# A change to a kernel

A Trainium2 kernel in raw Bass. Each change is traced through the code before it is run; then its result is given, and at the end why.

## The inputs

The reference program's inputs, by name, type and shape:

~~~text
L0_attn_x: float32 [1, 2048, 256]
L0_attn_Wqkv: float32 [256, 768]
L0_attn_Wlr: float32 [256, 12]
L0_attn_Wm: float32 [256, 4]
L0_attn_bm: float32 [4]
L0_attn_Ws: float32 [256, 4]
L0_attn_bs: float32 [4]
L0_attn_Wo: float32 [256, 256]
L0_attn_w0: float32 [4, 64, 64]
L0_attn_w1: float32 [4, 64, 64]
L0_attn_w2: float32 [4, 64, 64]
L0_attn_o_norm_g: float32 [64]
L0_attn_qk_scale: float32 [256, 2]
L0_attn_qk_offset: float32 [256, 2]
L0_ffn_gate_w: float32 [32, 256]
L0_ffn_gate_bias: float32 [32]
L0_ffn_fc1_w: float32 [128, 256]
L0_ffn_fc2_w: float32 [256, 128]
L0_ffn_w1: float32 [32, 128, 128]
L0_ffn_w2: float32 [32, 128, 128]
L0_ffn_shared_up_w: float32 [512, 256]
L0_ffn_shared_down_w: float32 [256, 512]
~~~

## The kernel

This version passes the check below. Parts that the changes do not touch are left out, as marked.

~~~python
import math
from contextlib import ExitStack
import concourse.bass as bass
from concourse import mybir
ALU = mybir.AluOpType
ACT = mybir.ActivationFunctionType
F32 = mybir.dt.float32
I32 = mybir.dt.int32
U32 = mybir.dt.uint32
AX_X = mybir.AxisListType.X
P = 128
D = 256
KT = D // P
HD = 64
NH = 4
G = 2
AHD = 128
NAH = D // AHD
E = 32
NG = 4
EPG = E // NG
SH = 512
SC = SH // P
EU = 4
ROW = P + EPG
RING = 3
# ... lines 27 to 35 stand in the diff
ATT_SCALE = AHD ** -0.5
ROUTED_SCALE = 2.5
NEG = -1e30
TAKEN = -2e30
NS = [(4.0848, -6.8946, 2.927), (3.9505, -6.3029, 2.6377), (3.7418, -5.5913, 2.3037),
      (2.8769, -3.1427, 1.2046), (2.8366, -3.0525, 1.2012)]
NI = len(NS)
LR, MOM, SCL, GATE, SMALL = 0, 12, 16, 20, 52
class Expect:
    def __init__(self, eng, sem, name, first=1, step=1):
        self.eng, self.sem, self.step, self.due = eng, sem, step, first
    def wait(self, skip=0):
        self.eng.wait_ge(self.sem, self.due)
        self.due += self.step + skip
def tiles_of(n):
    return [0] if n == 0 else [t for t in (2 * n - 1, 2 * n) if t < 16]
def build(nc, x, wall_d, rows_d, wo, fast_d, affine_d, fc1T, fc2T, e1T, e2T, upT, downT, ident_d, fixed_d, out):
    T = x.shape[0]
    NT = T // P
    LAST = NT - 1
    NL = NT // 2 + 1
    NJ = 2 * NT + NG - 1
    UNITS = NJ * HALVES
    SORT_STEP, SCAT_STEP = 1, 2
    xs_d = nc.dram_tensor("sorted_rows", [NJ * P, ROW], F32)
    cw_d = nc.dram_tensor("tile_weights", [NJ, P * EPG], F32)
    y_d = nc.dram_tensor("sorted_out", [NJ * P, P], F32)
    with ExitStack() as ctx:
        def sb(name, shape, dtype=F32):
            return ctx.enter_context(nc.sbuf_tensor(name, shape, dtype))
        def bank(name):
            return ctx.enter_context(nc.psum_tensor(name, [P, 512], F32))
        def sem(name):
            return ctx.enter_context(nc.semaphore(name))
        wall = sb("wall", [P, KT, 3 * D + SMALL])
        wo_s = sb("wo_s", [P, KT, D])
        gf_s = sb("gf_s", [P, KT, P + E])
        fc2_s = sb("fc2_s", [P, D])
        up_s = sb("up_s", [P, KT, SH])
        down_s = sb("down_s", [P, SC, D])
        e1_s = [sb(f"e1_s{b}", [P, EPG, P]) for b in range(RING)]
        e2_s = [sb(f"e2_s{b}", [P, EPG, P]) for b in range(RING)]
        xs = [sb(f"xs{b}", [P, ROW]) for b in range(RING)]
# ... lines 79 to 170 left out
        before = sb("before", [P, P])
# ... lines 172 to 221 left out
        e_qkn, e_mm, e_mmc = (sem(n) for n in ("qkn_ready", "mom_summed", "mom_mean"))
        e_pnv, e_pnqk, e_vT, e_qkT = (sem(n) for n in ("v_turned", "qkn_turned", "vT_ready", "qkT_ready"))
        e_lt, e_ex, e_ln, e_lr, e_kl = (sem(n) for n in ("lr_steps", "lr_exp", "lr_ln", "lr_ready", "kl_ready"))
        e_k, e_kc, e_kd, e_ku, e_dgr = (per_group(n) for n in ("k_side", "k_copied", "k_steps", "k_u", "dgba"))
        e_dw, e_G, e_s3, e_ssb, e_sst, e_pw, e_x = (per_group(n) for n in ("dw", "G", "s3", "ssb", "sst", "pw", "X"))
        e_t, e_xt, e_am = (per_group(n) for n in ("turn", "XT", "Am"))
        e_prod, e_mp = (per_group(n) for n in ("product", "Mp"))
        e_up, e_rn, e_wn, e_bd, e_wt, e_WT = (per_group(n) for n in ("upd", "rn", "Wn", "W1BD", "wt", "WT"))
        e_qs, e_gsig, e_gt1, e_gh, e_qo, e_to = (sem(n) for n in ("q_side", "gate_sig", "gt1", "gh", "q_out", "to_copied"))
        e_msq, e_rms, e_tf, e_ttt = (sem(n) for n in ("ms", "rms", "ttt_steps", "ttt_ready"))
        e_at, e_aT, e_win, e_as, e_sm, e_nb, e_pr = (sem(n) for n in ("raw_turned", "aT", "window", "scores", "masked", "negmax", "probs"))
        e_ap, e_prT, e_av, e_at2, e_comb, e_ct, e_combT = (sem(n) for n in ("probs_turned", "prT", "att_pv", "att_steps", "comb", "comb_turned", "combT"))
        e_mask = sem("mask_ready")
        e_rt, e_gl, e_scores, e_pre = (sem(n) for n in ("route_steps", "logits", "gate_scores", "gate_products"))
        e_jrow = sem("jrow")
        e_zeroed, e_scat = sem("rows_zeroed"), sem("rows_scattered")
        e_tile, e_rows, e_gate = ([sem(f"{n}{b}") for b in range(RING)] for n in (
            "tile_weights_in", "tile_rows_in", "gate_rows"))
        e_xst, e_xsT, e_h, e_hs, e_hw, e_y, e_yo = (sem(n) for n in (
            "rows_turned", "xsT_ready", "h", "h_relu_sq", "h_weighted", "y", "y_copied"))
        e_ysto = [sem(f"y_stored{b}") for b in range(2)]
        e_gat = [sem(f"y_gathered{t}") for t in range(4)]
        e_ys, e_yt, e_yT, e_f2, e_fin = (sem(n) for n in ("y_sum", "y_turned", "yT", "fc2_done", "fin_ready"))
        e_lr_steps, e_nmx = sem("lr_sum_steps"), sem("max_ready")
        e_sd = sem("shared_added")
        e_out, e_ot = (sem(n) for n in ("out_mm", "out_ready"))
        NCONST, NLATER, NFFN = 2, 3, 5
        def turned(t):
            return 1 if t == 0 else 2 + (t - 1) // 2
        SLOTS = sorted([(s, "shared", q) for q, s in enumerate(SHARED)] + [(FIRST + n, "rows", n) for n in range(UNITS)])
        at_slot = {s: (u, kind, n) for u, (s, kind, n) in enumerate(SLOTS)}
        def h_unit(i, k):
            return at_slot.get(PER * i + k, (None, None, None))
        def y_unit(i, k):
            return at_slot.get(PER * i + k - 2, (None, None, None))
        def turn_tile(i, k):
            n = PER * i + k - FIRST - 2
            j = 0 if n == -2 else (n + 3) // 2 if n >= -1 and n % 2 else NJ
            return j if j < NJ else None
        def shared_before(s):
            return sum(q + 2 <= s for q in SHARED)
        def turns_before(s):
            return sum(turn_tile(0, k) is not None for k in range(s))
# ... lines 265 to 271 stand in the diff
        block = ctx.enter_context(nc.Block())
        @block.sync
        def _(sp):
            xv = x.rearrange("(t p) d -> p t d", p=P)
            sp.dma_start(x_all[:, 0, :], x[0:P, :]).then_inc(e_x0, 16)
            sp.dma_start(ident[:, :], ident_d[:, :]).then_inc(e_ident, 16)
            for dst, src in ((wall[:, :, :], wall_d[:, :, :]),
                             (rows[:, :], rows_d.partition_broadcast(P))):
                sp.dma_start(dst, src).then_inc(e_const, 16)
            sp.dma_start(x_all[:, 1:5, :], xv[:, 1:5, :]).then_inc(e_x1, 16)
            for dst, src in ((fixed[:, :, :], fixed_d[:, :, :]), (affine[:, :, :], affine_d[:, :, :]),
                             (wo_s[:, :, :], wo.rearrange("(k p) n -> p k n", p=P))):
                sp.dma_start(dst, src).then_inc(e_later, 16)
            sp.dma_start(x_all[:, 5:NT, :], xv[:, 5:NT, :]).then_inc(e_x2, 16)
            sp.wait_ge(e_init, 2)
            blank = xs_d.rearrange("(a b) c -> a (b c)", a=P)
            width = NJ * ROW // 5
            for n in range(5):
                sp.dma_start(blank[:, n * width:(n + 1) * width], zero).then_inc(e_zeroed, 16)
            def load(j):
                b = j % RING
                if j >= RING:
                    sp.wait_ge(e_y, at_slot[FIRST + HALVES * (j - RING + 1) - 1][0] + 1)
                else:
                    sp.wait_ge(e_rt, RT_OWNERS)
                    sp.wait_ge(e_zeroed, 16 * 5)
                first = sp.value_load(owner_i[0:1, j:j + 1], min_val=0, max_val=E - EPG)
                sp.dma_start(e1_s[b][:, :, :], e1T[:, bass.ds(first, EPG), :]).then_inc(e_tile[b], 16)
                sp.dma_start(e2_s[b][:, :, :], e2T[:, bass.ds(first, EPG), :]).then_inc(e_tile[b], 16)
            def gather_rows(j):
                b = j % RING
                if j == 0:
                    sp.wait_ge(e_scat, 16 * 2 * NT)
                sp.dma_start(xs[b][:, :], xs_d[j * P:(j + 1) * P, :]).then_inc(e_rows[b], 16)
            def spread(j):
                b, n = j % RING, j // RING
                sp.wait_ge(e_rows[b], 16 * (n + 1))
                sp.dma_start(cw_d[j, :].rearrange("(p e) -> p e", p=P), xs[b][:, P:ROW]).then_inc(e_gate[b], 16)
                sp.wait_ge(e_gate[b], 32 * n + 16)
                sp.dma_start(cwb[b][:, :], cw_d[j, :].partition_broadcast(P)).then_inc(e_gate[b], 16)
            def keep(j):
                sp.wait_ge(e_yo, j + 1)
                sp.dma_start(y_d[j * P:(j + 1) * P, :], yo[j % 2][:, :]).then_inc(e_ysto[j % 2], 16)
# ... lines 315 to 333 left out
        def _(pool):
# ... lines 335 to 343 left out
            def scatter(n):
                t, j = n // 2, n % 2
                if n == 0:
                    pool.wait_ge(e_rt, RT_ALL)
# ... lines 348 to 396 left out
            def body(i, last):
# ... lines 398 to 408 left out
                fill = {3: [lambda: rms_pow(i), lambda: move(i, "output norm", 6)],
                        9: [lambda: prep_n8(m), lambda: move(i, "key norm", 6)],
                        16: [lambda: window(m)], 17: [lambda: prep_kl(m)]}
                if first:
                    fill[13] = [restore_mask]
                    for n, st in ((5, 1), (6, 4), (7, 6), (8, 8)):
                        fill[st] = fill.get(st, []) + [lambda n=n: prep_rstd(n)]
                for st in range(4 * NI):
                    for f in fill.get(st, []):
# ... lines 418 to 442 left out
        def _(act):
# ... lines 444 to 474 left out
            def prep_qk(m):
                act.wait_ge(e_pqa, m + 1)
                act.wait_ge(e_at, m)
                act.wait_ge(e_slv, m)
                a(sig[:, 0:2 * D], M0[:, :], ACT.Sigmoid)
                a(raw[:, 0:2 * D], M0[:, :], ACT.Copy).then_inc(e_rawqk, 1)
            def prep_v(m):
                act.wait_ge(e_pqb, m + 1)
                act.wait_ge(e_win, 2 * m)
                a(sig[:, 2 * D:3 * D], M1[:, 0:D], ACT.Sigmoid)
                a(raw[:, 2 * D:3 * D], M1[:, 0:D], ACT.Copy).then_inc(e_rawv, 1)
            def prep_small(m):
                act.wait_ge(e_z, m + 1)
                act.wait_ge(e_ttt, m)
                a(sgs[:, :], z[:, MOM:GATE], ACT.Sigmoid).then_inc(e_sgs, 1)
# ... lines 490 to 527 left out
            def q_out(i):
                act.wait_ge(e_qo, i + 1)
                a(to[:, :], M1[:, 0:D], ACT.Copy)
                a(tsq[:, :], M1[:, 0:D], ACT.Square).then_inc(e_to, 1)
# ... lines 532 to 541 left out
            def h_sq(i, k):
                u, kind, n = h_unit(i, k)
                if u is None:
                    return
                flat = hb[u % RING][:, :, :].rearrange("p s t -> p (s t)")
                act.wait_ge(e_hs, 2 * u + 1)
                a(flat, flat, ACT.Square).then_inc(e_hs, 1)
# ... lines 549 to 571 left out
            def y_slot(i, k):
                y_side(i, k)
                extra(i, k, 0)
            def h_first(i, k):
                h_relu(i, k)
                extra(i, k, 1)
            def h_slot(i, k):
                h_first(i, k)
                h_sq(i, k)
            def probs(i):
                act.wait_ge(e_nb, i + 1)
                for h in range(NAH):
                    ins = a(pr[:, h].rearrange("p w k -> p (w k)"), sm[:, h].rearrange("p w k -> p (w k)"), ACT.Exp,
                            bias=r2[:, 1, h:h + 1], scale=ATT_SCALE, accum_out=r2[:, 2, h:h + 1])
                ins.then_inc(e_pr, 1)
            def probs_T(i):
                act.wait_ge(e_ap, i + 1)
                a(prT[:, :, :, :].rearrange("p h w k -> p (h w k)"), M1[:, :], ACT.Copy).then_inc(e_prT, 1)
            def comb_T(i):
                act.wait_ge(e_ct, i + 1)
                a(combT[:, :, :].rearrange("p h k -> p (h k)"), M1[:, 0:D], ACT.Copy).then_inc(e_combT, 1)
            def last_yT(n):
                act.wait_ge(e_yt, n + 1)
                a(yT[:, :, :].rearrange("p n c -> p (n c)"), HB[:, 0:2 * P], ACT.Copy).then_inc(e_yT, 1)
            def body(i, last):
                if last:
                    gate_sig(i)
                    last_yT(5)
                    act.preload_act_table_set("natural_log_exp_and_others")
                    q_out(i)
                    last_yT(6)
                    probs(i)
                    probs_T(i)
                    last_yT(7)
                    comb_T(i)
                    return
                m = i + 1
                k_side(i, 0)
                k_side(i, 1)
                gate_sig(i)
                if i:
                    h_sq(i - 1, PER - 1)
                y_slot(i, 0)
                h_slot(i, 0)
                def to_exp():
                    act.preload_act_table_set("natural_log_exp_and_others")
                def to_sigmoid():
# ... lines 619 to 626 stand in the diff
                        15: [lambda: lr_ln(m), lambda: probs_T(i)], 16: [lambda: h_sq(i, 5)], 17: [to_sigmoid]}
                if i == SORT_STEP:
                    fill[0].append(gate_scores)
                if i == LAST - 1:
                    for n, st in ((0, 4), (1, 8), (2, 12), (3, 16)):
                        fill[st] = fill.get(st, []) + [lambda n=n: last_yT(n)]
                for st in range(4 * NI):
                    if st == 0:
                        for g in range(G):
                            xt(i, g, st // 4)
                    if st % 4 == 3:
                        for g in range(G):
                            ns_x(i, g, st // 4)
                    for f in fill.get(st, []):
                        f()
                y_slot(i, 6)
                comb_T(i)
                h_slot(i, 6)
                y_slot(i, 7)
                if i == LAST - 1:
                    last_yT(4)
                for g in range(G):
                    w_T(m, g)
                h_first(i, 7)
            act.preload_act_table_set("sigmoid_and_others")
            act.wait_ge(e_init, 2)
            ln_xnT(0)
            prep_qk(0)
            prep_v(0)
            prep_small(0)
            prep_sq8(0)
            for g in range(G):
                w_T(0, g)
            prep_vT(0)
            act.preload_act_table_set("natural_log_exp_and_others")
            lr_exp(0)
            prep_qkT(0)
            lr_ln(0)
            act.preload_act_table_set("sigmoid_and_others")
            ln_apply(1)
            body(0, False)
            for i in range(1, LAST):
                body(i, False)
            body(LAST, True)
        @block.tensor
        def _(pe):
# ... lines 673 to 701 left out
            def prefixes():
                pe.wait_ge(e_rt, RT_SELECTED)
                pe.wait_ge(e_gl, NT // 2)
                chosen = sel[:, :, :].rearrange("p t g -> p (t g)")
                mm(YB[:, 0:NT * NG], before[:, :], chosen)
                mm(YB[:, NT * NG:2 * NT * NG], ones[:, :], chosen).then_inc(e_pre, 1)
            def prep_qk(m):
                pe.wait_ge(e_xnT, turned(m))
                pe.wait_ge(e_gh, m)
                mm(M0[:, :], xnT_all[:, m, 0, :], wall[:, 0, 0:2 * D], True, False)
# ... lines 712 to 715 left out
            def prep_v(m):
                pe.wait_ge(e_to, m)
                for k in range(KT):
                    ins = mm(M1[:, 0:D + GATE], xnT_all[:, m, k, :], wall[:, k, 2 * D:3 * D + GATE], k == 0, k == KT - 1)
                ins.then_inc(e_pqb, 1)
            def prep_mom(m):
                pe.wait_ge(e_sgs, m + 1)
                mm(M1[:, 0:NH], ones[:, :], sgs[:, 0:NH]).then_inc(e_mm, 1)
            def prep_turn_v(m):
                pe.wait_ge(e_slv, m + 1)
                pe.wait_ge(e_rawqk, m + 1)
                for g in range(G):
                    ins = pe.transpose(M0[:, g * P:(g + 1) * P], sl[:, 2 * D + g * P:2 * D + (g + 1) * P], ident[:, :])
                ins.then_inc(e_pnv, 1)
# ... lines 730 to 814 left out
            def q_out(i):
                pe.wait_ge(e_gh, i + 1)
                pe.wait_ge(e_aT, i + 1)
                for g in range(G):
                    ins = mm(M1[:, g * P:(g + 1) * P], gh[:, g, :], WT[g][:, W1, :])
                ins.then_inc(e_qo, 1)
# ... lines 821 to 836 left out
            def att_turn_p(i, last):
                pe.wait_ge(e_pr, i + 1)
                if last:
                    pe.wait_ge(e_to, i + 1)
                else:
                    pe.wait_ge(e_qkT, i + 2)
                for h in range(NAH):
                    for w in range(2):
                        n = 2 * h + w
                        ins = pe.transpose(M1[:, n * P:(n + 1) * P], pr[:, h, w, :], ident[:, :])
                ins.then_inc(e_ap, 1)
            def att_pv(i):
                pe.wait_ge(e_prT, i + 1)
                for h in range(NAH):
                    for w in range(2):
                        ins = mm(M0[:, h * P:(h + 1) * P], prT[:, h, w, :], vw[:, w, h * P:(h + 1) * P], w == 0, w == 1)
                ins.then_inc(e_av, 1)
# ... lines 854 to 870 left out
            def shared_down(u, q):
                s = SHARED[q] + 2
# ... lines 873 to 877 left out
                else:
                    pe.wait_ge(e_rt, RT_TOTALS)
# ... lines 880 to 883 left out
            def h_slot(i, k):
                u, kind, n = h_unit(i, k)
                if u is not None:
                    if u == 0:
                        pe.wait_ge(e_xnT, NL)
                    else:
                        pe.wait_ge(e_hs, 2 * u - 1)
                    if kind == "shared":
                        ins = shared_up(n)
                    else:
                        j, b = n // HALVES, n // HALVES % RING
                        if n % HALVES == 0:
                            pe.wait_ge(e_xsT, j + 1)
                            pe.wait_ge(e_tile[b], 32 * (j // RING + 1))
                        for e in range(EU):
                            ins = mm(HB[:, e * P:(e + 1) * P], e1_s[b][:, n % HALVES * EU + e, :], xsT[j % 2][:, :])
                    ins.then_inc(e_h, 1)
                extra(i, k, 1)
            def y_slot(i, k):
                u, kind, n = y_unit(i, k)
                if kind == "shared":
                    shared_down(u, n).then_inc(e_y, 1)
                elif kind == "rows":
                    j, b = n // HALVES, n // HALVES % RING
                    pe.wait_ge(e_hw, n + 1)
                    if n % HALVES == 0:
                        pe.wait_ge(e_yo, j)
                        pe.wait_ge(e_xsT, min(j + 2, NJ))
                        pe.wait_ge(e_sd, shared_before(PER * i + k))
                    for e in range(EU):
                        first, final = n % HALVES == 0 and e == 0, n % HALVES == HALVES - 1 and e == EU - 1
                        ins = mm(YB[:, 0:P], hb[u % RING][:, e, :], e2_s[b][:, n % HALVES * EU + e, :], first, final)
                    ins.then_inc(e_y, 1)
                j = turn_tile(i, k)
                if j is not None:
                    turn_rows(j, PER * i + k)
                extra(i, k, 0)
# ... lines 921 to 932 left out
                    ins = pe.transpose(HB[:, l * P:(l + 1) * P], ys[:, l, :], ident[:, :])
                ins.then_inc(e_yt, 1)
            def last_fc2(n):
                pe.wait_ge(e_yT, n + 1)
                pe.wait_ge(e_fin, n)
                pe.wait_ge(e_sd, len(SHARED))
                for l in range(2):
                    ins = mm(YB[:, l * D:(l + 1) * D], yT[:, l, :], fc2_s[:, :])
                ins.then_inc(e_f2, 1)
            def out_wo(i):
                pe.wait_ge(e_combT, i + 1)
                pe.wait_ge(e_comb, i + 1)
                for k in range(KT):
                    ins = mm(M0[:, 0:D], combT[:, k, :], wo_s[:, k, :], k == 0, k == KT - 1)
                ins.then_inc(e_out, 1)
            def body(i, last):
                if last:
                    q_side(i)
                    att_turn(i)
                    last_turn(5)
                    q_out(i)
                    last_fc2(5)
                    att_scores(i, True)
                    last_turn(6)
                    att_turn_p(i, True)
                    last_fc2(6)
                    att_pv(i)
                    last_turn(7)
                    turn_comb(i)
                    last_fc2(7)
                    out_wo(i)
                    return
                m = i + 1
                k_side(i, 0)
                k_side(i, 1)
                q_side(i)
                att_turn(i)
                y_slot(i, 0)
                grads(i, 0)
                grads(i, 1)
                h_slot(i, 0)
                prep_qk(m)
                sums(i, 0)
# ... lines 976 to 987 stand in the diff
                    for n, st in ((0, 3), (1, 7), (2, 11), (3, 15)):
                        fill[st] = fill.get(st, []) + [lambda n=n: last_turn(n)]
                    for n, st in ((0, 6), (1, 10), (2, 14), (3, 18)):
                        fill[st] = fill.get(st, []) + [lambda n=n: last_fc2(n)]
                for st in range(4 * NI):
                    for g in range(G):
                        if st % 4 == 0:
                            if st == 0:
                                ns_turn(g)
                            if st == 0 and g == 0:
                                h_slot(i, 1)
                        elif st % 4 == 1:
                            ns_gram(g, st // 4)
                            if st == 1 and g == 0:
                                y_slot(i, 2)
                        elif st % 4 == 2:
                            ns_square(g, st // 4)
                        else:
                            ns_apply(g, st // 4)
                    for f in fill.get(st, []):
                        f()
                y_slot(i, 6)
                turn_comb(i)
                h_slot(i, 6)
                if i == LAST - 1:
                    last_turn(4)
                    last_fc2(4)
                out_wo(i)
                y_slot(i, 7)
                turn_w(m, 0)
                h_slot(i, 7)
                turn_w(m, 1)
            ln_turned(0)
            for g in range(G):
                turn_w(0, g)
            pe.wait_ge(e_const, 16 * NCONST)
            prep_qk(0)
            prep_qk_more(0)
            prep_v(0)
            prep_mom(0)
            prep_turn_v(0)
            prep_turn_qk(0)
            pe.wait_ge(e_ffn_w, 16 * NFFN)
# ... lines 1031 to 1036 left out
        def _(dve):
# ... lines 1038 to 1078 left out
            def prep_z(m):
                dve.wait_ge(e_rawv, m + 1)
                nc.vector.tensor_tensor(z[:, :], M1[:, D:D + GATE], bias[:, 0:GATE], ALU.add).then_inc(e_z, 1)
            def prep_silu_qk(m):
                dve.wait_ge(e_rawqk, m + 1)
                nc.vector.tensor_tensor(sl[:, 0:2 * D], raw[:, 0:2 * D], sig[:, 0:2 * D], ALU.mult).then_inc(e_slqk, 1)
            def prep_silu_v(m):
                dve.wait_ge(e_kl, m)
                dve.wait_ge(e_pnv, m)
                nc.vector.tensor_tensor(sl[:, 2 * D:3 * D], raw[:, 2 * D:3 * D], sig[:, 2 * D:3 * D], ALU.mult)\
                    .then_inc(e_slv, 1)
            def prep_ss8(m):
                dve.wait_ge(e_sq8, m + 1)
                nc.vector.tensor_reduce(r8[:, 0, :], heads(sq8[:, :], 8), AX_X, ALU.add).then_inc(e_ss8, 1)
            def prep_qkn(m):
                dve.wait_ge(e_n8, m + 1)
                nc.vector.tensor_scalar(r8[:, 2, :], r8[:, 1, :], 1e-5, None, ALU.add).then_inc(e_r8, 1)
                dve.wait_ge(e_r8, 2 * m + 1)
                nc.vector.reciprocal(r8[:, 3, :], r8[:, 2, :]).then_inc(e_r8, 1)
                dve.wait_ge(e_r8, 2 * m + 2)
                dve.wait_ge(e_pnqk, m)
                dve.wait_ge(e_kl, m)
                nc.vector.tensor_tensor(heads(qkn[:, :], 8), heads(sl[:, 0:2 * D], 8),
                                        r8[:, 3, :].unsqueeze(2).to_broadcast([P, 8, HD]), ALU.mult).then_inc(e_qkn, 1)
# ... lines 1103 to 1108 left out
            def lr_a(m):
                dve.wait_ge(e_z, m + 1)
                nc.vector.scalar_tensor_tensor(lt[:, 0, :], z[:, LR:MOM], -1.0, z[:, LR:MOM], ALU.mult, ALU.min).then_inc(e_lt, 1)
            def lr_b(m):
                dve.wait_ge(e_ex, m + 1)
                nc.vector.tensor_scalar(lt[:, 2, :], lt[:, 1, :], 1.0, None, ALU.add).then_inc(e_lt, 1)
                dve.wait_ge(e_lt, 3 * m + 2)
                nc.vector.tensor_scalar(lt[:, 4, :], lt[:, 2, :], -1.0, None, ALU.add)
                nc.vector.reciprocal(lt[:, 5, :], lt[:, 2, :]).then_inc(e_lt, 1)
                dve.wait_ge(e_lt, 3 * m + 3)
                nc.vector.tensor_tensor(lt[:, 6, :], lt[:, 1, :], lt[:, 4, :], ALU.subtract).then_inc(e_lr_steps, 1)
                dve.wait_ge(e_lr_steps, 3 * m + 1)
                nc.vector.tensor_tensor(lt[:, 6, :], lt[:, 6, :], lt[:, 5, :], ALU.mult).then_inc(e_lr_steps, 1)
            def lr_c(m):
                dve.wait_ge(e_ln, m + 1)
                nc.vector.scalar_tensor_tensor(lt[:, 7, :], z[:, LR:MOM], 0.0, lt[:, 3, :], ALU.max, ALU.add)\
                    .then_inc(e_lr_steps, 1)
                dve.wait_ge(e_lr_steps, 3 * m + 3)
                dve.wait_ge(e_kl, m)
                nc.vector.tensor_tensor(lr[:, :, :].rearrange("p h n -> p (h n)"), lt[:, 7, :], lt[:, 6, :], ALU.add)\
                    .then_inc(e_lr, 1)
# ... lines 1130 to 1228 left out
            def q_ms(i):
                dve.wait_ge(e_to, i + 1)
                nc.vector.tensor_reduce(r4[:, 0, :], heads(tsq[:, :], NH), AX_X, ALU.add).then_inc(e_msq, 1)
                dve.wait_ge(e_msq, 2 * i + 1)
                nc.vector.tensor_scalar(r4[:, 0, :], r4[:, 0, :], 1.0 / HD, 1e-5, ALU.mult, ALU.add).then_inc(e_msq, 1)
            def q_norm(i):
                nc.vector.tensor_tensor(r4[:, 2, :], z[:, SCL:GATE], sgs[:, SCL - MOM:GATE - MOM], ALU.mult).then_inc(e_tf, 1)
                dve.wait_ge(e_tf, 3 * i + 1)
                dve.wait_ge(e_rms, i + 1)
                nc.vector.tensor_tensor(r4[:, 3, :], r4[:, 2, :], r4[:, 1, :], ALU.mult).then_inc(e_tf, 1)
                dve.wait_ge(e_tf, 3 * i + 2)
                nc.vector.tensor_tensor(heads(tt1[:, :], NH), heads(to[:, :], NH),
                                        r4[:, 3, :].unsqueeze(2).to_broadcast([P, NH, HD]), ALU.mult).then_inc(e_tf, 1)
                dve.wait_ge(e_tf, 3 * i + 3)
                nc.vector.tensor_tensor(heads(ttt[:, :], NH), heads(tt1[:, :], NH),
                                        og_s[:, :].unsqueeze(1).to_broadcast([P, NH, HD]), ALU.mult).then_inc(e_ttt, 1)
# ... lines 1245 to 1276 left out
            def route():
# ... lines 1278 to 1281 left out
                def group_best(part):
                    def run():
                        for t in range(part * 4, part * 4 + 4):
                            for n in range(NG):
                                ins = nc.vector.max(g8[:, t, n, :], sbias[:, t, n * EPG:(n + 1) * EPG])
                        return ins
                    return run
                def group_sum():
                    return tt(gs[:, :, :], g8[:, :, :, 0], g8[:, :, :, 1], ALU.add)
                def beaten():
# ... lines 1292 to 1298 left out
                def group_wins():
                    return nc.vector.tensor_reduce(wins[:, :, :], beat[:, :, :, :], AX_X, ALU.add)
                def selected():
                    return ts(sel[:, :, :], wins[:, :, :], 1.5, None, ALU.is_gt)
                def penalty():
                    return ts(pen[:, :, :], wins[:, :, :], 1.5, 1.0, ALU.is_gt, ALU.subtract)
                def masked():
# ... lines 1306 to 1308 left out
                def best(part):
                    def run():
                        for t in range(part * 8, part * 8 + 8):
                            ins = nc.vector.max(m8[:, t, :], msk[:, t, :])
                        return ins
                    return run
                def best_marked(part):
                    def run():
                        for t in range(part * 4, part * 4 + 4):
                            ins = nc.vector.match_replace(mr[:, t, :], m8[:, t, :], msk[:, t, :], TAKEN)
                        return ins
                    return run
                def chosen():
# ... lines 1322 to 1329 left out
                def totals():
# ... lines 1331 to 1336 left out
                def doubling(n):
                    def run():
                        by = 1 << n
                        src, dst = pre[n % 2], pre[1 - n % 2]
                        nc.vector.tensor_copy(dst[:, 1:1 + by, :], src[:, 1:1 + by, :])
                        return tt(dst[:, 1 + by:NT + 1, :], src[:, 1 + by:NT + 1, :], src[:, 1:NT + 1 - by, :], ALU.add)
                    return run
                def enough():
# ... lines 1345 to 1347 left out
                def group_tiles():
# ... lines 1349 to 1353 left out
                            return nc.vector.tensor_copy(tg[:, 1, 0:1], tg[:, 0, 0:1])
                        nc.vector.tensor_copy(tg[:, 2, n:n + 1], tg[:, 1, n - 1:n])
                        return tt(tg[:, 1, n:n + 1], tg[:, 1, n - 1:n], tg[:, 0, n:n + 1], ALU.add)
                    return run
                def owners():
                    return tt(late[:, :, :], tg[:, 1, 0:NG - 1].unsqueeze(1).to_broadcast([P, NJ, NG - 1]),
                              jrow_f[:, :].unsqueeze(2).to_broadcast([P, NJ, NG - 1]), ALU.is_le)
                def owner_sum():
                    return nc.vector.tensor_reduce(owner[:, :], late[:, :, :], AX_X, ALU.add)
                def owner_row():
                    return ts(owner_i[:, :], owner[:, :], float(EPG), None, ALU.mult)
                def group_base():
                    return ts(tg[:, 3, :], tg[:, 2, :], float(P), 1.0, ALU.mult, ALU.add)
                def rank():
                    return tt(slot[:, 0, :, :], pref_s[:, :, :], pre[0][:, 0:NT, :], ALU.add)
                def placed():
                    return tt(slot[:, 1, :, :], slot[:, 0, :, :], tg[:, 3, :].unsqueeze(1).to_broadcast([P, NT, NG]), ALU.add)
                def own():
                    return tt(slot[:, 0, :, :], slot[:, 1, :, :], sel[:, :, :], ALU.mult)
                def high():
                    nc.vector.tensor_reduce(dest[:, 2, :], slot[:, 0, :, :], AX_X, ALU.add)
                    return nc.vector.tensor_reduce(dest[:, 0, :], slot[:, 0, :, :], AX_X, ALU.max)
                def low():
                    tt(which[:, 0, :, :], slot[:, 0, :, :], dest[:, 0, :].unsqueeze(2).to_broadcast([P, NT, NG]), ALU.is_equal)
                    return tt(dest[:, 1, :], dest[:, 2, :], dest[:, 0, :], ALU.subtract)
                def indices():
                    tt(which[:, 1, :, :], sel[:, :, :], which[:, 0, :, :], ALU.subtract)
                    return ts(dest_i[:, :, :].rearrange("p t j -> p j t"), dest[:, 0:2, :], -1.0, None, ALU.add)
                def picked(j):
                    def run():
                        return tt(cpick[:, :, :, :].rearrange("p t g c -> p (t g) c"),
                                  cw[:, :, :].rearrange("p t (g c) -> p (t g) c", g=NG),
                                  which[:, j, :, :].rearrange("p t g -> p (t g)").unsqueeze(2).to_broadcast([P, NT * NG, EPG]),
                                  ALU.mult)
                    return run
                def summed(j):
                    def run():
                        ins = nc.vector.tensor_reduce(xsrc[:, :, j, P:ROW], cpick[:, :, :, :].rearrange("p t g c -> p t c g"),
                                                      AX_X, ALU.add)
                        return ins
                    return run
                def after(step):
                    def run():
# ... lines 1397 to 1407 stand in the diff
                u, kind, n = h_unit(i, k)
                if kind != "rows":
                    return
                j, b = n // HALVES, n // HALVES % RING
                dve.wait_ge(e_hs, 2 * u + 2)
                if n % HALVES == 0:
                    dve.wait_ge(e_gate[b], 32 * (j // RING + 1))
                c = n % HALVES * EU
                gate = cwb[b][:, :].rearrange("p (t e) -> p e t", e=EPG)[:, c:c + EU, :]
                nc.vector.tensor_tensor(hb[u % RING][:, :, :], hb[u % RING][:, :, :], gate, ALU.mult).then_inc(e_hw, 1)
            def shared_add(i, k):
                u, kind, q = y_unit(i, k)
                if kind != "shared":
                    return
                dve.wait_ge(e_y, u + 1)
                dve.wait_ge(e_ot, min(i + (k == PER - 1), q + 1))
                nc.vector.tensor_tensor(x_all[:, q, :], YB[:, D:2 * D], x_all[:, q, :], ALU.add).then_inc(e_sd, 1)
            def last_sum(n):
                if n % 2 == 0:
                    dve.wait_ge(e_gat[n // 2], 16 * 8)
                dve.wait_ge(e_yt, n)
                nc.vector.tensor_tensor(ys[:, :, :], xsrc[:, 2 * n:2 * n + 2, 0, 0:P], xsrc[:, 2 * n:2 * n + 2, 1, 0:P], ALU.add)\
                    .then_inc(e_ys, 1)
            def last_out(n):
                dve.wait_ge(e_f2, n + 1)
                dve.wait_ge(e_ot, min(2 * n + 2, NT))
                dve.wait_ge(e_sd, len(SHARED))
                if n >= 2:
                    dve.wait_ge(e_stored[n % 2], 16 * (n // 2))
                nc.vector.tensor_tensor(fin[n % 2][:, :, :], YB[:, :].rearrange("p (n c) -> p n c", n=2), x_all[:, 2 * n:2 * n + 2, :],
                                        ALU.add).then_inc(e_fin, 1)
            def total(i):
                dve.wait_ge(e_out, i + 1)
                dve.wait_ge(e_sd, shared_before(PER * i + PER - 2))
                nc.vector.tensor_tensor(x_all[:, i, :], M0[:, 0:D], x_all[:, i, :], ALU.add).then_inc(e_ot, 1)
            def body(i, last):
                if last:
                    q_gate(i)
                    att_scale(i)
                    last_sum(6)
                    q_ms(i)
                    last_out(5)
                    att_mask(i)
                    att_max(i)
                    q_norm(i)
                    last_sum(7)
                    last_out(6)
                    att_out(i)
                    total(i)
                    last_out(7)
                    return
                m = i + 1
                k_side(i)
                if i:
                    h_weight(i - 1, PER - 1)
                q_gate(i)
                grad(i)
                shared_add(i, 0)
                sum_copy(i, 0)
                sum_copy(i, 1)
# ... lines 1468 to 1480 stand in the diff
                        fill[st] = fill.get(st, []) + [lambda n=n: last_sum(n)]
                    for n, st in ((0, 8), (1, 12), (2, 16), (3, 18)):
                        fill[st] = fill.get(st, []) + [lambda n=n: last_out(n)]
                if i == 0:
                    for n, st in ((5, 0), (6, 2), (7, 4), (8, 6)):
                        fill[st] = fill.get(st, []) + [lambda n=n: ln_stats(n)]
                    for n, st in ((5, 2), (6, 4), (7, 6), (8, 8)):
                        fill[st] = [lambda n=n: ln_shift(n)] + fill.get(st, [])
                for st in range(4 * NI):
                    for g in range(G):
                        if st % 4 in (1, 2):
                            (ns_a, ns_m)[st % 4 - 1](i, g, st // 4)
                        if st == 4 * NI - 1:
                            update(i, g)
                    for f in fill.get(st, []):
                        f()
                    if st % 4 != 1 and (i, st) > (SORT_STEP, 1):
                        for n in range(1 if i == SORT_STEP else 3 if st % 4 == 3 else 2):
                            if routing:
                                routing.pop(0)()
# ... lines 1501 to 1507 stand in the diff
                shared_add(i, 7)
                h_weight(i, 6)
                if i == LAST - 1:
                    last_out(4)
                    last_sum(5)
            dve.wait_ge(e_init, 2)
            ln_stats(0)
            ln_first()
            ns_consts()
            dve.wait_ge(e_ttw, 16 * G)
            for g in range(G):
                row_sums(0, g)
            for g in range(G):
                dve.wait_ge(e_pw[g], 1)
                nc.vector.tensor_copy(nrm[g][:, :], r3[g][:, 4, :]).then_inc(e_up[g], 3)
            w_bd(0)
            dve.wait_ge(e_const, 16 * NCONST)
            prep_z(0)
            prep_silu_qk(0)
            prep_silu_v(0)
            prep_ss8(0)
            lr_a(0)
            prep_mean(0)
            ln_stats(1)
            ln_stats(2)
            prep_qkn(0)
            lr_b(0)
            ln_shift(1)
            ln_shift(2)
            ln_stats(3)
            ln_stats(4)
            lr_c(0)
            ln_shift(3)
            ln_shift(4)
            routing = route()
            dve.wait_ge(e_later, 16 * NLATER)
            nc.vector.tensor_scalar(before[:, :], fixed[:, 2, :], 0.0, None, ALU.is_lt)
            dve.wait_ge(e_jrow, 1)
            nc.vector.tensor_copy(jrow_f[:, :], jrow[:, :])
            nc.vector.tensor_scalar(jrow_p[:, :], jrow[:, 0:NT], float(P), None, ALU.mult).then_inc(e_jrow, 1)
            body(0, False)
            for i in range(1, LAST):
                body(i, False)
# ... lines 1551 to 1579 left out
~~~

## The check

Each version is built for the chip and then run in the instruction-level simulator with its race detector on. The run must end, and the outputs must be finite and agree with the reference within bounds. A version can fail by a data race, a semaphore race, a deadlock, NaN or inf, wrong values, a read of memory that it has not written, or a refusal by the build. The simulator fills memory that was never written with NaN and refuses most reads of bytes that still belong to an earlier tile.

## Change 1, to the kernel above

~~~diff
--- before.py
+++ after.py
@@ -27,9 +27,8 @@
 HALVES = EPG // EU
 PER = 8
 FIRST = 4 * PER + 5
-SHARED = [2 * PER + 1, 2 * PER + 2, 2 * PER + 3, 2 * PER + 5, 2 * PER + 6, 2 * PER + 7,
-          3 * PER, 3 * PER + 1, 3 * PER + 3, 3 * PER + 4, 3 * PER + 6, 3 * PER + 7, 4 * PER, 4 * PER + 1,
-          13 * PER + 3, 13 * PER + 5]
+SHARED = [PER + 5, PER + 6, PER + 7, 2 * PER + 2, 2 * PER + 3, 2 * PER + 5, 2 * PER + 6,
+          3 * PER, 3 * PER + 2, 3 * PER + 4, 3 * PER + 6, 4 * PER, 4 * PER + 2, 13 * PER + 3, 13 * PER + 4, 13 * PER + 6]
 W0, W2, W1 = range(3)
 BASE_LR = 0.01
 LR_INV = BASE_LR + math.log(-math.expm1(-BASE_LR))
@@ -265,7 +264,7 @@
         def ln_turn(i, k, half):
             order = {(0, 0): 1, (0, 1): 2, (1, 1): 3, (2, 1): 4, (3, 1): 5, (4, 1): 6, (5, 1): 7, (6, 1): 8}
             return order.get((k, half)) if i == 0 else None
-        RT_SELECTED, RT_TOTALS, RT_OWNERS, RT_ALL = 9, 19, 32, 46
+        RT_SELECTED, RT_TOTALS, RT_OWNERS, RT_ALL = 9, 12, 25, 46
         def gate_pair(i, k, half):
             order = {(0, 1, 0): 0, (0, 2, 0): 1, (0, 3, 0): 2, (0, 4, 0): 3, (0, 5, 0): 4, (0, 6, 0): 5, (0, 7, 0): 6, (1, 0, 0): 7}
             return order.get((i, k, half))
@@ -619,8 +618,8 @@
                     act.preload_act_table_set("sigmoid_and_others")
                 y_slot(i, 1)
                 fill = {0: [lambda: h_slot(i, 1)], 1: [lambda: y_slot(i, 2)], 2: [lambda: q_out(i)], 3: [lambda: h_slot(i, 2)],
-                        4: [lambda: prep_qk(m)], 5: [lambda: prep_v(m), lambda: h_slot(i, 3)],
-                        7: [lambda: prep_small(m), lambda: y_slot(i, 3)],
+                        4: [lambda: prep_qk(m)], 6: [lambda: prep_v(m), lambda: h_first(i, 3)],
+                        7: [lambda: prep_small(m), lambda: h_sq(i, 3), lambda: y_slot(i, 3)],
                         8: [lambda: prep_sq8(m)], 9: [lambda: prep_vT(m), lambda: y_slot(i, 4), to_exp],
                         10: [lambda: h_first(i, 4)], 11: [lambda: lr_exp(m), lambda: h_sq(i, 4)], 12: [lambda: prep_qkT(m)],
                         13: [lambda: probs(i), lambda: y_slot(i, 5)], 14: [lambda: h_first(i, 5)],
@@ -976,12 +975,12 @@
                 sums(i, 1)
                 prep_qk_more(m)
                 y_slot(i, 1)
-                fill = {2: [lambda: q_out(i)], 3: [lambda: h_slot(i, 2)], 4: [lambda: prep_v(m)],
-                        5: [lambda: h_slot(i, 3)], 7: [lambda: y_slot(i, 3)], 8: [lambda: prep_mom(m)],
-                        9: [lambda: prep_turn_v(m), lambda: y_slot(i, 4)], 10: [lambda: h_slot(i, 4)],
+                fill = {2: [lambda: q_out(i)], 3: [lambda: h_slot(i, 2)],
+                        5: [lambda: prep_v(m)], 6: [lambda: h_slot(i, 3)], 7: [lambda: y_slot(i, 3)],
+                        9: [lambda: prep_mom(m), lambda: prep_turn_v(m), lambda: y_slot(i, 4)], 10: [lambda: h_slot(i, 4)],
                         11: [lambda: att_scores(i, False)], 12: [lambda: prep_turn_qk(m)],
                         13: [lambda: y_slot(i, 5)], 14: [lambda: h_slot(i, 5)],
-                        15: [lambda: att_turn_p(i, False)], 16: [lambda: att_pv(i)]}
+                        15: [lambda: att_turn_p(i, False)], 17: [lambda: att_pv(i)]}
                 if i == SORT_STEP:
                     fill[14] = [prefixes] + fill[14]
                 if i == LAST - 1:
@@ -1397,11 +1396,11 @@
                         rt.wait()
                         step().then_inc(e_rt, 1)
                     return run
-                rest = [group_best(0), group_best(1), group_best(2), group_best(3), group_sum, beaten, group_wins, selected, penalty, masked,
-                        best(0), best(1), best_marked(0), best_marked(1), best_marked(2), best_marked(3), chosen,
-                        totals, doubling(0), doubling(1), doubling(2), doubling(3), enough, group_tiles,
+                rest = [group_best(0), group_best(1), group_best(2), group_best(3), group_sum, beaten, group_wins, selected,
+                        penalty, masked, totals, doubling(0), doubling(1), doubling(2), doubling(3), enough, group_tiles,
                         group_end(0), group_end(1), group_end(2), group_end(3), owners, owner_sum, owner_row, group_base,
                         rank, placed, own, high, low, indices,
+                        best(0), best(1), best_marked(0), best_marked(1), best_marked(2), best_marked(3), chosen,
                         chosen_sum, inverse, weights, picked(0), summed(0), picked(1), summed(1)]
                 return [lambda: biased().then_inc(e_rt, 1)] + [after(step) for step in rest]
             def h_weight(i, k):
@@ -1468,13 +1467,13 @@
                 h_weight(i, 0)
                 x_first(i)
                 fill = {0: [lambda: shared_add(i, 1), lambda: att_scale(i)], 2: [lambda: h_weight(i, 1), lambda: shared_add(i, 2)],
-                        3: [lambda: q_ms(i)], 5: [lambda: q_norm(i), lambda: prep_silu_qk(m)],
-                        6: [lambda: h_weight(i, 2), lambda: prep_z(m)],
-                        7: [lambda: prep_silu_v(m), lambda: h_weight(i, 3)], 8: [lambda: prep_ss8(m), lambda: shared_add(i, 3)],
+                        3: [lambda: q_ms(i)], 4: [lambda: q_norm(i)],
+                        6: [lambda: prep_silu_qk(m), lambda: h_weight(i, 2), lambda: prep_z(m)],
+                        7: [lambda: prep_silu_v(m)], 8: [lambda: h_weight(i, 3), lambda: prep_ss8(m), lambda: shared_add(i, 3)],
                         9: [lambda: prep_mean(m)],
                         10: [lambda: lr_a(m), lambda: prep_qkn(m), lambda: shared_add(i, 4)],
                         12: [lambda: att_mask(i)], 13: [lambda: att_max(i)],
-                        14: [lambda: lr_b(m), lambda: shared_add(i, 5)], 15: [lambda: h_weight(i, 4)], 16: [lambda: lr_c(m)],
+                        14: [lambda: lr_b(m), lambda: shared_add(i, 5)], 15: [lambda: h_weight(i, 4)], 16: [lambda: lr_c(m)], 17: [lambda: h_weight(i, 5)],
                         18: [lambda: att_out(i)]}
                 if i == LAST - 1:
                     for n, st in ((0, 0), (1, 5), (2, 9), (3, 13)):
@@ -1501,7 +1500,6 @@
                 if i == LAST - 1:
                     last_sum(4)
                 shared_add(i, 6)
-                h_weight(i, 5)
                 renorm(m)
                 w_bd(m)
                 total(i)
~~~

### Trace

1. Hunks in order.
 - `SHARED`: shared-expert slots move (units in `HB`, `hb`, `YB[:, D:2*D]`, `x_all`; counts `e_y`, `e_hs`, `e_sd`).
 - `RT_TOTALS` 19→12, `RT_OWNERS` 32→25 (`e_rt`).
 - ACT fill: `prep_v` 5→6, `h_slot(i,3)` split into `h_first` at 6 and `h_sq` at 7 (`M1`, `raw`, `sig`, `hb`).
 - PE fill: `prep_v` 4→5, `h_slot(i,3)` 5→6, `prep_mom` 8→9, `att_pv` 16→17 (`M0`, `M1`, `HB`).
 - Route list: `best`, `best_marked`, `chosen` move behind `indices`.
 - DVE fill: `q_norm` 5→4, `prep_silu_qk` 5→6, `h_weight(i,3)` 7→8, `h_weight(i,5)` to 17.
 - DVE tail: the old `h_weight(i, 5)` goes.

2. Slot list. With PER=8: 13,14,15,18,19,21,22,24,26,28,30,32,34,107,108,110. That is 16 entries, one per token tile. NT=16 gives NJ=35, HALVES=2, UNITS=70, so rows take 37..106. No entry collides. The last y slot is 112 = (14,0), and bodies run to slot 119. All `e_y` and ring numbers come from `at_slot`, so they follow.

3. First shared unit: is its input ready? Slot 13 is (1,5). `pe.wait_ge(e_xnT, NL)` with NL=9 covers all turned tiles. The extras end at (1,0,0), earlier on PE. Raw `x_all` is normalised by the end of body 0, and the first `shared_add` is (1,7), behind this unit. Nothing overwrites a tile before its norm.

4. Route counts. biased 1, group_best 2–5, group_sum 6, beaten 7, group_wins 8, selected 9, penalty 10, masked 11, totals 12, doubling 13–16, enough 17, group_tiles 18, group_end 19–22, owners 23, owner_sum 24, owner_row 25, group_base 26, rank, placed, own, high, low, indices 27–32, best 33–34, marked 35–38, chosen 39, chosen_sum to summed(1) 40–46. The constants 9, 12, 25, 46 all match. Data: `own` reads `sel` (9) and `slot`; `best` reads `msk` (11). The visible producers precede their readers. The bodies of `chosen` and `totals` are left out.

5. Does the earlier `totals` deadlock on `prefixes`? In body 1 one step is popped at stages 2,3,4,6,7,8,10,11,12,14,15,16,18,19. `selected` falls on 12, `totals` on 16. PE issues `prefixes` at 14 after `e_rt` 9 and `e_gl` 8. The cycle does not exist. PE y slot 15 = (1,7) is behind both, and `pe.wait_ge(e_rt, RT_TOTALS)` keeps the shared product out of `YB` until the totals are read; which q the `else` serves is left out, but q=0 is the natural case. Body 2 pops up to 35 more, reaching 46.

6. `YB` and `x_all` order.
 - y slots: 15,16,17,20,21,23,24,26,28,30,32,34,36,109,110,112.
 - q=0 at (1,7): `e_ot` ≥ min(2,1)=1. q=1 at (2,0): ≥2, met by `total(1)`. q=2 at (2,1): ≥ min(2,3)=2.
 - `total(2)` waits `shared_before(22)` = 5, and the fifth add is slot 21, DVE stage 14, ahead of it. The q=2 update is thereby ordered with `total(2)`.
 - (2,7): q=5, `e_ot` ≥ min(3,6)=3, issued after `total(2)`.
 - Neighbouring slots 15/16/17: each product can wait for an add whose DVE position precedes anything PE still owes it. The waits in `shared_down` before reuse of `YB` are left out.
 - Turn at slot 37 = (4,5), PE stage 13: the slot 36 add is at DVE stage 10.
 - Tail: `last_fc2(0)` in body 14 waits `e_sd` 16; the last add is (14,0), before the DVE stages.

7. `e_hs` counts. ACT order is now relu 3 (stage 6), square 3 (7), relu 4 (10), square 4 (11), relu 5 (14), square 5 (16), slot 6, relu 7, then square 7 in the next body. Every relu follows the previous square, so 2u+1 and 2u+2 keep their meaning. PE's `2*u - 1` wait remains right.

8. `prep_v` chain. PE stage 5 waits `e_to` ≥ m (ACT stage 2), ACT stage 6 waits `e_pqb`, DVE `prep_z` at 6 waits `e_rawv`, ACT `prep_small` at 7 waits `e_z` and `e_ttt` ≥ m. `q_norm(i)`, at DVE 4, reads the old `z` and `sgs`; `prep_z(m)` follows it through `e_rawv` on the same queue. Is `z` safe though an in-order queue is not a data fence? The Trainium skill (VectorE: DVE Perf Modes) warns of same-engine reads after writes; here the read is first, and later `q_norm` steps wait `e_tf` from that read before `prep_z` can issue. `sgs` is closed by `act.wait_ge(e_ttt, m)`.

9. `q_norm` at stage 4 needs `e_rms` from Pool stage 3, fed by `q_ms` at DVE 3. In body 0 the list becomes `ln_shift(6)`, `q_norm`, `ln_stats(7)`; Pool `prep_rstd(6)` at 4 needs only `ln_stats(6)` at DVE 2. No loop. PE's `h_slot(0,3)` extra at stage 6 turns tile group 5, shifted at DVE 2.

10. `prep_mom` at 9 writes `M1` after `e_sgs`, which follows `e_z` and `e_rawv`, so both readers of `M1` have finished. DVE `prep_mean` at 9 comes after its own `ns_a`, and PE can reach `prep_mom` without that `ns_a`. `att_pv` at 17 waits `e_prT` (ACT 15); `att_out` is DVE 18. `M0` sees the same sequence as before.

11. `h_weight` order: 0,1,2,3,4 (15), 5 (17), 6 at the end, 7 next body; `e_hw` stays n+1. At 17 it waits for square 5, ACT 16, whose predecessors need DVE only up to 14. For k=5, n=8i−32 is even, so `e_gate` is waited as well. Could SP owe that row only after PE's y (i,6)? That would close a cycle through `ns_m` at 18. PE's turn of tile 0 at (4,5), stage 13, already requires gathered rows, and `spread` itself waits only `e_rows` and `e_gate`. The SP order of `spread` against `keep` is left out, so this remains the riskiest point.

12. Fill dictionaries: the new missing keys (DVE 5, PE 4, 8 and 16, ACT 5) are reached only through `fill.get`, or not at all. `fill[0].append` and `fill[14]` still exist.

13. Weighing. No printed line yields a fault. The riskiest new access is the first shared product at (1,7) into `YB`, closed by `RT_TOTALS` = 12 matching `totals`; next is `h_weight(i,5)` at stage 17, resting on unprinted SP order. The forecast is that the version passes, with a deadlock as the main remaining danger.

Verdict before the run: it passes the check (chance of passing: 80 in 100).

### Result

The version passed the check. It also gave the right result on a Trainium2 chip.

## Why change 1 passed

A near version deadlocked:

~~~text
DeadlockException: Deadlock detected!
simulate(): machine quiescent with 31 timeline(s) still parked — deadlock:
  core 0 I-10728: parked on SemWait { wait: SyncWait { sync_type: semaphore, id: 127, ant_name: Some("sq8"), wait_mode: sem_ge_imm, wait_value: Some(2), wait_reg: None }, receive_overhead_ns: 7 }
  core 0 I-1690: parked on SemWait { wait: SyncWait { sync_type: semaphore, id: 198, ant_name: Some("ttt_ready"), wait_mode: sem_ge_imm, wait_value: Some(1), wait_reg: None }, receive_overhead_ns: 8 }
[cut]
~~~

From that version to this one:

~~~diff
--- before.py
+++ after.py
@@ -1468,9 +1468,9 @@
                 x_first(i)
                 fill = {0: [lambda: shared_add(i, 1), lambda: att_scale(i)], 2: [lambda: h_weight(i, 1), lambda: shared_add(i, 2)],
-                        3: [lambda: q_ms(i)],
+                        3: [lambda: q_ms(i)], 4: [lambda: q_norm(i)],
                         6: [lambda: prep_silu_qk(m), lambda: h_weight(i, 2), lambda: prep_z(m)],
                         7: [lambda: prep_silu_v(m)], 8: [lambda: h_weight(i, 3), lambda: prep_ss8(m), lambda: shared_add(i, 3)],
                         9: [lambda: prep_mean(m)],
-                        10: [lambda: lr_a(m), lambda: prep_qkn(m), lambda: shared_add(i, 4)], 11: [lambda: q_norm(i)],
+                        10: [lambda: lr_a(m), lambda: prep_qkn(m), lambda: shared_add(i, 4)],
                         12: [lambda: att_mask(i)], 13: [lambda: att_max(i)],
                         14: [lambda: lr_b(m), lambda: shared_add(i, 5)], 15: [lambda: h_weight(i, 4)], 16: [lambda: lr_c(m)], 17: [lambda: h_weight(i, 5)],
~~~

The weak place is where `q_norm(i)` stands in the DVE order. ACT's stage 7 runs `prep_small(m)`, which waits `act.wait_ge(e_ttt, m)`. Only `q_norm(i)` raises `e_ttt`. ACT reaches `prep_sq8(m)` at stage 8, behind that wait, and DVE's `prep_ss8(m)` at stage 8 waits `dve.wait_ge(e_sq8, m + 1)`. So `q_norm(i)` has to precede DVE stage 8.

The near version put it in `11: [lambda: q_norm(i)]`. In body 0, m = 1. ACT parks on "ttt_ready" at 1 and DVE likely parks on "sq8" at 2, exactly the two values in the message. `q_norm(0)` stands behind DVE's wait, which closes the cycle. The message names no engines; pairing each wait with its engine comes from the code.

Here `4: [lambda: q_norm(i)]` follows `3: [lambda: q_ms(i)]`. Its wait on `e_rms` is fed by Pool's `rms_pow(i)` at stage 3, whose body is left out. `e_ttt` therefore reaches 1 without `sq8`. The early place also keeps the read of the old `z` ahead of `prep_z(m)` at stage 6.

The rule comes from the code and the message: an engine's in-order queue must issue the producer before a wait that depends on it through another engine.

The trace in hindsight. The forecast was right. Steps 8 and 9 decided it: step 8 sets `prep_small` at ACT 7 against `e_ttt` and places `q_norm(i)` at DVE 4, and step 9 traces `e_rms` back to `q_ms` at DVE 3. They do not spell out the return edge through `e_sq8`, but the order they establish excludes it. Steps 5 and 6 left `shared_down` waits open, step 11 left SP's order of `spread` and `keep` open, and step 9 relied on unprinted Pool bodies. The pass settles those doubts in the checker for this version, and the correct chip result agrees. Step 13 ranked `YB` and `h_weight(i,5)` as riskiest; the near run shows the `q_norm` position was a real deadlock edge too.

To carry over. When per-stage work is moved in a multi-engine schedule, follow each semaphore it raises to the waiting engine, then check what that engine issues behind the wait and whether the producer's own queue waits for it earlier.
